# Feed-forward layer norm: reciprocal square root with a seed tensor, spread of the row scales by transposes, and an earlier hidden block in the first tensor-engine step

A Trainium2 kernel in raw Bass, reviewed for correctness before it was run.

## The reference

~~~python
import numpy as np
import jax
import jax.numpy as jnp
def _softmax(x, axis=-1):
    return jax.nn.softmax(x, axis=axis)
def _gelu(x):
    return jax.nn.gelu(x, approximate=True)
def _silu(x):
    return jax.nn.silu(x)
def _sigmoid(x):
    return jax.nn.sigmoid(x)
def _layernorm(x, axis=-1, eps=1e-05):
    m = jnp.mean(x, axis=axis, keepdims=True)
    v = jnp.var(x, axis=axis, keepdims=True)
    return (x - m) / jnp.sqrt(v + eps)
def _scatter_add(tgt, idx, src, axis=0):
    return tgt.at[idx].add(src)
def _segment_sum(src, seg, n):
    return jax.ops.segment_sum(src, seg, n)
kernel_name = 'mk_prb_d1_jaxref_r8_e626aa'
def setup_inputs(seed: int=0):
    np.random.seed(seed)
    _w = jnp.asarray
    def _L0_attn_setup():
        import jax, jax.numpy as jnp
        import numpy as np
        EMBED_DIM = 128
        NUM_HEADS = 16
        HEAD_DIM = EMBED_DIM // NUM_HEADS
        SEQ_LEN = 128
        BATCH = 4
        MAX_REL_POS = 2
        def _rel_index(length_q, length_k):
            q = jnp.arange(length_q)[:, None]
            k = jnp.arange(length_k)[None, :]
            return jnp.clip(k - q, -MAX_REL_POS, MAX_REL_POS) + MAX_REL_POS
        key = jax.random.key(seed)
        ks = jax.random.split(key, 12)
        s = 1.0 / np.sqrt(EMBED_DIM)
        x = jax.random.normal(ks[0], (BATCH, SEQ_LEN, EMBED_DIM), dtype=jnp.float32)
        W_q = jax.random.normal(ks[1], (EMBED_DIM, EMBED_DIM), dtype=jnp.float32) * s
        b_q = jnp.zeros((EMBED_DIM,), dtype=jnp.float32)
        W_k = jax.random.normal(ks[2], (EMBED_DIM, EMBED_DIM), dtype=jnp.float32) * s
        b_k = jnp.zeros((EMBED_DIM,), dtype=jnp.float32)
        W_v = jax.random.normal(ks[3], (EMBED_DIM, EMBED_DIM), dtype=jnp.float32) * s
        b_v = jnp.zeros((EMBED_DIM,), dtype=jnp.float32)
        W_o = jax.random.normal(ks[4], (EMBED_DIM, EMBED_DIM), dtype=jnp.float32) * s
        b_o = jnp.zeros((EMBED_DIM,), dtype=jnp.float32)
        lim = float(np.sqrt(6.0 / (2 * MAX_REL_POS + 1 + HEAD_DIM)))
        rel_k_table = jax.random.uniform(ks[5], (2 * MAX_REL_POS + 1, HEAD_DIM), jnp.float32, -lim, lim)
        rel_v_table = jax.random.uniform(ks[6], (2 * MAX_REL_POS + 1, HEAD_DIM), jnp.float32, -lim, lim)
        return {'x': x, 'W_q': W_q, 'b_q': b_q, 'W_k': W_k, 'b_k': b_k, 'W_v': W_v, 'b_v': b_v, 'W_o': W_o, 'b_o': b_o, 'rel_k_table': rel_k_table, 'rel_v_table': rel_v_table}
    _L0_attn_in = _L0_attn_setup()
    def _L0_ffn_setup():
        import jax, jax.numpy as jnp
        import numpy as np
        DIM = 128
        DEPTH = 6
        HEADS = 16
        DIM_HEAD = 64
        WINDOW = 32
        INNER = HEADS * DIM_HEAD
        DIM_INNER = int(DIM * 4 * 2 / 3)
        QK_SCALE = 8.0
        def shift_tokens(t):
            a, s = jnp.split(t, 2, -1)
            s = jnp.pad(s, ((0, 0), (1, 0), (0, 0)))[:, :-1]
            return jnp.concatenate([a, s], -1)
        def l2norm(t):
            return t / jnp.maximum(jnp.linalg.norm(t, axis=-1, keepdims=True), 1e-12)
        def rotate_half(x):
            x1, x2 = jnp.split(x, 2, -1)
            return jnp.concatenate([-x2, x1], -1)
        def rotary_tables(n):
            half = jnp.arange(0, DIM_HEAD, 2, dtype=jnp.float32)
            inv_freq = 1.0 / 10000.0 ** (half / DIM_HEAD)
            t = jnp.arange(n, dtype=jnp.float32)
            freqs = t[:, None] * inv_freq[None, :]
            freqs = jnp.concatenate([freqs, freqs], -1)
            base_scale = (half + 0.4 * DIM_HEAD) / (1.4 * DIM_HEAD)
            power = (t - n // 2) / (WINDOW // 2)
            scale = base_scale[None, :] ** power[:, None]
            scale = jnp.concatenate([scale, scale], -1)
            return (freqs, scale)
        def local_attention(q, k, v):
            b, h, n, d = q.shape
            w = WINDOW
            nw = n // w
            bq = q.reshape(b, h, nw, w, d)
            bk = k.reshape(b, h, nw, w, d)
            bv = v.reshape(b, h, nw, w, d)
            def look(t):
                p = jnp.pad(t, ((0, 0), (0, 0), (1, 0), (0, 0), (0, 0)))
                return jnp.concatenate([p[:, :, :nw], p[:, :, 1:]], axis=3)
            bk2, bv2 = (look(bk), look(bv))
            seq = jnp.arange(n).reshape(nw, w)
            seq_p = jnp.pad(seq, ((1, 0), (0, 0)), constant_values=-1)
            jt = jnp.concatenate([seq_p[:nw], seq_p[1:]], axis=1)
            it = seq[:, :, None]
            jb = jt[:, None, :]
            mask = (it < jb) | (it > jb + w) | (jb == -1)
            sim = jnp.einsum('bhwie,bhwje->bhwij', bq, bk2) * QK_SCALE
            sim = jnp.where(mask, -jnp.finfo(sim.dtype).max, sim)
            attn = jax.nn.softmax(sim, -1)
            out = jnp.einsum('bhwij,bhwje->bhwie', attn, bv2)
            return out.reshape(b, h, n, d)
        def attn_layer(x, Wqkv, qs, ksc, Wo):
            b, n, _ = x.shape
            qkv = x @ Wqkv
            q, k, v = jnp.split(qkv, 3, -1)
            sh = lambda t: t.reshape(b, n, HEADS, DIM_HEAD).transpose(0, 2, 1, 3)
            q, k, v = (sh(q), sh(k), sh(v))
            q = l2norm(q) * qs
            k = l2norm(k) * ksc
            freqs, scale = rotary_tables(n)
            cos, sin = (jnp.cos(freqs), jnp.sin(freqs))
            q = q * cos * scale + rotate_half(q) * sin * scale
            inv = 1.0 / scale
            k = k * cos * inv + rotate_half(k) * sin * inv
            out = local_attention(q, k, v)
            out = out.transpose(0, 2, 1, 3).reshape(b, n, INNER)
            return out @ Wo
        def ffn_layer(x, g, bln, W1, b1, W2, b2):
            mu = x.mean(-1, keepdims=True)
            var = ((x - mu) ** 2).mean(-1, keepdims=True)
            xn = (x - mu) / jnp.sqrt(var + 1e-05) * g + bln
            hg = xn @ W1 + b1
            a, gate = jnp.split(hg, 2, -1)
            return a * jax.nn.gelu(gate, approximate=False) @ W2 + b2
        key = jax.random.key(seed)
        ks = jax.random.split(key, 8)
        B, N = (2, 256)
        init = lambda k, shape: jax.random.normal(k, shape, jnp.float32) * 0.02
        return {'x': jax.random.normal(ks[0], (B, N, DIM), jnp.float32), 'Wqkv': init(ks[1], (DEPTH, DIM, 3 * INNER)), 'q_scale': jnp.ones((DEPTH, DIM_HEAD), jnp.float32), 'k_scale': jnp.ones((DEPTH, DIM_HEAD), jnp.float32), 'Wo': init(ks[2], (DEPTH, INNER, DIM)), 'ln_g': jnp.ones((DEPTH, DIM), jnp.float32), 'ln_b': jnp.zeros((DEPTH, DIM), jnp.float32), 'W1': init(ks[3], (DEPTH, DIM, 2 * DIM_INNER)), 'b1': jnp.zeros((DEPTH, 2 * DIM_INNER), jnp.float32), 'W2': init(ks[4], (DEPTH, DIM_INNER, DIM)), 'b2': jnp.zeros((DEPTH, DIM), jnp.float32)}
    _L0_ffn_in = _L0_ffn_setup()
    _d = {'L0_attn_x': _L0_attn_in['x'], 'L0_attn_W_q': _L0_attn_in['W_q'], 'L0_attn_b_q': _L0_attn_in['b_q'], 'L0_attn_W_k': _L0_attn_in['W_k'], 'L0_attn_b_k': _L0_attn_in['b_k'], 'L0_attn_W_v': _L0_attn_in['W_v'], 'L0_attn_b_v': _L0_attn_in['b_v'], 'L0_attn_W_o': _L0_attn_in['W_o'], 'L0_attn_b_o': _L0_attn_in['b_o'], 'L0_attn_rel_k_table': _L0_attn_in['rel_k_table'], 'L0_attn_rel_v_table': _L0_attn_in['rel_v_table'], 'L0_ffn_Wqkv': _L0_ffn_in['Wqkv'], 'L0_ffn_q_scale': _L0_ffn_in['q_scale'], 'L0_ffn_k_scale': _L0_ffn_in['k_scale'], 'L0_ffn_Wo': _L0_ffn_in['Wo'], 'L0_ffn_ln_g': _L0_ffn_in['ln_g'], 'L0_ffn_ln_b': _L0_ffn_in['ln_b'], 'L0_ffn_W1': _L0_ffn_in['W1'], 'L0_ffn_b1': _L0_ffn_in['b1'], 'L0_ffn_W2': _L0_ffn_in['W2'], 'L0_ffn_b2': _L0_ffn_in['b2']}
    _x0 = _d['L0_attn_x']
    _d['L0_attn_x'] = jax.random.normal(jax.random.fold_in(jax.random.key(seed), 1), (8, 512, 128), dtype=_x0.dtype)
    del _x0
    return _d
def reference(L0_attn_x, L0_attn_W_q, L0_attn_b_q, L0_attn_W_k, L0_attn_b_k, L0_attn_W_v, L0_attn_b_v, L0_attn_W_o, L0_attn_b_o, L0_attn_rel_k_table, L0_attn_rel_v_table, L0_ffn_Wqkv, L0_ffn_q_scale, L0_ffn_k_scale, L0_ffn_Wo, L0_ffn_ln_g, L0_ffn_ln_b, L0_ffn_W1, L0_ffn_b1, L0_ffn_W2, L0_ffn_b2):
    def _L0_attn_ref(x, W_q, b_q, W_k, b_k, W_v, b_v, W_o, b_o, rel_k_table, rel_v_table):
        import jax, jax.numpy as jnp
        import numpy as np
        EMBED_DIM = 128
        NUM_HEADS = 16
        HEAD_DIM = EMBED_DIM // NUM_HEADS
        SEQ_LEN = 128
        BATCH = 4
        MAX_REL_POS = 2
        def _rel_index(length_q, length_k):
            q = jnp.arange(length_q)[:, None]
            k = jnp.arange(length_k)[None, :]
            return jnp.clip(k - q, -MAX_REL_POS, MAX_REL_POS) + MAX_REL_POS
        B, S, E = x.shape
        H, D = (NUM_HEADS, HEAD_DIM)
        scale = jnp.sqrt(jnp.asarray(D, x.dtype))
        Q = x @ W_q + b_q
        K = x @ W_k + b_k
        V = x @ W_v + b_v
        Qh = Q.reshape(B, S, H, D).transpose(0, 2, 1, 3)
        Kh = K.reshape(B, S, H, D).transpose(0, 2, 1, 3)
        Vh = V.reshape(B, S, H, D).transpose(0, 2, 1, 3)
        scores = jnp.einsum('bhqd,bhkd->bhqk', Qh, Kh)
        idx = _rel_index(S, S)
        rel_k = rel_k_table[idx]
        scores = (scores + jnp.einsum('bhqd,qkd->bhqk', Qh, rel_k)) / scale
        causal = jnp.tril(jnp.ones((S, S), dtype=bool))
        scores = jnp.where(causal[None, None], scores, jnp.asarray(-1000000000.0, scores.dtype))
        attn = jax.nn.softmax(scores, axis=-1)
        out = jnp.einsum('bhqk,bhkd->bhqd', attn, Vh)
        rel_v = rel_v_table[idx]
        out = out + jnp.einsum('bhqk,qkd->bhqd', attn, rel_v)
        out = out.transpose(0, 2, 1, 3).reshape(B, S, E)
        return out @ W_o + b_o
    def _L0_ffn_ref(x, Wqkv, q_scale, k_scale, Wo, ln_g, ln_b, W1, b1, W2, b2):
        import jax, jax.numpy as jnp
        import numpy as np
        DIM = 128
        DEPTH = 6
        HEADS = 16
        DIM_HEAD = 64
        WINDOW = 32
        INNER = HEADS * DIM_HEAD
        DIM_INNER = int(DIM * 4 * 2 / 3)
        QK_SCALE = 8.0
        def shift_tokens(t):
            a, s = jnp.split(t, 2, -1)
            s = jnp.pad(s, ((0, 0), (1, 0), (0, 0)))[:, :-1]
            return jnp.concatenate([a, s], -1)
        def l2norm(t):
            return t / jnp.maximum(jnp.linalg.norm(t, axis=-1, keepdims=True), 1e-12)
        def rotate_half(x):
            x1, x2 = jnp.split(x, 2, -1)
            return jnp.concatenate([-x2, x1], -1)
        def rotary_tables(n):
            half = jnp.arange(0, DIM_HEAD, 2, dtype=jnp.float32)
            inv_freq = 1.0 / 10000.0 ** (half / DIM_HEAD)
            t = jnp.arange(n, dtype=jnp.float32)
            freqs = t[:, None] * inv_freq[None, :]
            freqs = jnp.concatenate([freqs, freqs], -1)
            base_scale = (half + 0.4 * DIM_HEAD) / (1.4 * DIM_HEAD)
            power = (t - n // 2) / (WINDOW // 2)
            scale = base_scale[None, :] ** power[:, None]
            scale = jnp.concatenate([scale, scale], -1)
            return (freqs, scale)
        def local_attention(q, k, v):
            b, h, n, d = q.shape
            w = WINDOW
            nw = n // w
            bq = q.reshape(b, h, nw, w, d)
            bk = k.reshape(b, h, nw, w, d)
            bv = v.reshape(b, h, nw, w, d)
            def look(t):
                p = jnp.pad(t, ((0, 0), (0, 0), (1, 0), (0, 0), (0, 0)))
                return jnp.concatenate([p[:, :, :nw], p[:, :, 1:]], axis=3)
            bk2, bv2 = (look(bk), look(bv))
            seq = jnp.arange(n).reshape(nw, w)
            seq_p = jnp.pad(seq, ((1, 0), (0, 0)), constant_values=-1)
            jt = jnp.concatenate([seq_p[:nw], seq_p[1:]], axis=1)
            it = seq[:, :, None]
            jb = jt[:, None, :]
            mask = (it < jb) | (it > jb + w) | (jb == -1)
            sim = jnp.einsum('bhwie,bhwje->bhwij', bq, bk2) * QK_SCALE
            sim = jnp.where(mask, -jnp.finfo(sim.dtype).max, sim)
            attn = jax.nn.softmax(sim, -1)
            out = jnp.einsum('bhwij,bhwje->bhwie', attn, bv2)
            return out.reshape(b, h, n, d)
        def attn_layer(x, Wqkv, qs, ksc, Wo):
            b, n, _ = x.shape
            qkv = x @ Wqkv
            q, k, v = jnp.split(qkv, 3, -1)
            sh = lambda t: t.reshape(b, n, HEADS, DIM_HEAD).transpose(0, 2, 1, 3)
            q, k, v = (sh(q), sh(k), sh(v))
            q = l2norm(q) * qs
            k = l2norm(k) * ksc
            freqs, scale = rotary_tables(n)
            cos, sin = (jnp.cos(freqs), jnp.sin(freqs))
            q = q * cos * scale + rotate_half(q) * sin * scale
            inv = 1.0 / scale
            k = k * cos * inv + rotate_half(k) * sin * inv
            out = local_attention(q, k, v)
            out = out.transpose(0, 2, 1, 3).reshape(b, n, INNER)
            return out @ Wo
        def ffn_layer(x, g, bln, W1, b1, W2, b2):
            mu = x.mean(-1, keepdims=True)
            var = ((x - mu) ** 2).mean(-1, keepdims=True)
            xn = (x - mu) / jnp.sqrt(var + 1e-05) * g + bln
            hg = xn @ W1 + b1
            a, gate = jnp.split(hg, 2, -1)
            return a * jax.nn.gelu(gate, approximate=False) @ W2 + b2
        for i in range(DEPTH):
            x = attn_layer(shift_tokens(x), Wqkv[i], q_scale[i], k_scale[i], Wo[i]) + x
            x = ffn_layer(shift_tokens(x), ln_g[i], ln_b[i], W1[i], b1[i], W2[i], b2[i]) + x
        return x
    x = L0_attn_x
    xn = _layernorm(x, axis=-1)
    x = x + _L0_attn_ref(xn, L0_attn_W_q, L0_attn_b_q, L0_attn_W_k, L0_attn_b_k, L0_attn_W_v, L0_attn_b_v, L0_attn_W_o, L0_attn_b_o, L0_attn_rel_k_table, L0_attn_rel_v_table) + _L0_ffn_ref(xn, L0_ffn_Wqkv, L0_ffn_q_scale, L0_ffn_k_scale, L0_ffn_Wo, L0_ffn_ln_g, L0_ffn_ln_b, L0_ffn_W1, L0_ffn_b1, L0_ffn_W2, L0_ffn_b2)
    return x
_drawn_inputs = setup_inputs
def setup_inputs(seed=0):
    import zlib
    import numpy as np
    out = dict(_drawn_inputs(seed))
    spreads = {'L0_attn_b_q': (0.0, 2.0),
     'L0_attn_b_k': (0.0, 2.0),
     'L0_attn_b_v': (0.0, 0.466),
     'L0_attn_b_o': (0.0, 0.482),
     'L0_ffn_q_scale': (1.0, 0.6),
     'L0_ffn_k_scale': (1.0, 0.6),
     'L0_ffn_ln_g': (1.0, 0.6),
     'L0_ffn_ln_b': (0.0, 0.8),
     'L0_ffn_b1': (0.0, 0.8),
     'L0_ffn_b2': (0.0, 0.1)}
    factors = {'L0_attn_rel_k_table': 3.393, 'L0_ffn_W1': 3.701, 'L0_ffn_W2': 3.635}
    for name, (base, spread) in spreads.items():
        noise = np.random.default_rng([zlib.crc32(name.encode()), seed]).standard_normal(out[name].shape)
        drawn = base * np.exp(spread * noise) if base else spread * noise
        out[name] = jnp.asarray(drawn.astype(out[name].dtype))
    for name, factor in factors.items():
        out[name] = (out[name] * factor).astype(out[name].dtype)
    return out
~~~

## The kernel before

This version passed the check below.

Parts that the change does not touch are left out, as marked.

~~~python
from contextlib import ExitStack
import numpy as np
import concourse.bass as bass
from concourse import mybir
from concourse.alu_op_type import AluOpType as ALU
F32 = mybir.dt.float32
F32R = mybir.dt.float32r
BF16 = mybir.dt.bfloat16
I32 = mybir.dt.int32
ACT = mybir.ActivationFunctionType
X = mybir.AxisListType.X
P = 128
B, N, D = 8, 512, 128
TPS = N // P
H = 16
HA = D // H
HB = 64
INNER = H * HB
W = 32
NW = P // W
PAIRS = H // 2
LAYERS = 6
FF = int(D * 4 * 2 / 3)
FC = [(0, 128), (128, 128), (256, FF - 256)]
MASKED = -1.0e30
SCALE_A = float(np.float32(1.0) / np.sqrt(np.float32(HA)))
RSQRT_SEED = float(0x5F3759DF)
HB1 = HB + 1
MAX_ROW, SHUT_ROW = 3 * HA, 3 * HA + 1
C_ID = 0
C_ROPE = C_ID + P
C_MQ = C_ROPE + 4 * TPS * HB
C_MQ0 = C_MQ + 2 * W
C_FAR = C_MQ0 + 2 * W
C_FART = C_FAR + P
C_SEL = C_FART + P
C_NEAR = C_SEL + P
C_PART = C_NEAR + H
C_ONE = C_PART + 4
C_SHUT = C_ONE + 2
NCONST = C_SHUT + 1
# ... lines 42 to 78 left out
def bc(ap, where, n):
    ap = ap.unsqueeze(where)
    return ap.broadcast_to([n if i == where else m for i, m in enumerate(ap.shape)])
def rsqrt_steps(eng, sem, count, y, x, half_x, tmp, steps=3):
    def step(instruction):
        nonlocal count
        count = count + 1
        instruction.then_inc(sem, 1)
    step(eng.tensor_scalar(y.bitcast(I32), x.bitcast(I32), 1, None, ALU.arith_shift_right))
    eng.wait_ge(sem, count)
    step(eng.tensor_scalar(y.bitcast(I32), y.bitcast(I32), -1.0, RSQRT_SEED, ALU.mult, ALU.add))
    step(eng.tensor_scalar(half_x, x, -0.5, None, ALU.mult))
    for _ in range(steps):
        eng.wait_ge(sem, count)
        step(eng.tensor_tensor(tmp, y, y, ALU.mult))
        eng.wait_ge(sem, count)
        step(eng.tensor_tensor(tmp, tmp, half_x, ALU.mult))
        eng.wait_ge(sem, count)
        step(eng.scalar_tensor_tensor(y, tmp, 1.5, y, ALU.add, ALU.mult))
def rsqrt_refine(pool, sem, count, y, half_x, tmp, three_halves, steps):
    def step(instruction):
        nonlocal count
        count = count + 1
        instruction.then_inc(sem, 1)
    for n in range(steps):
        if n:
            pool.wait_ge(sem, count)
        step(pool.tensor_tensor(tmp, y, y, ALU.mult))
        pool.wait_ge(sem, count)
        step(pool.tensor_tensor(tmp, tmp, half_x, ALU.mult))
        pool.wait_ge(sem, count)
        step(pool.tensor_tensor(tmp, tmp, three_halves, ALU.add))
        pool.wait_ge(sem, count)
        step(pool.tensor_tensor(y, y, tmp, ALU.mult))
RSQRT_OPS = 3 + 3 * 3
PARAMS = {}
for name, columns in (("w_pad", 2 * H * 4 * HA), ("w_all", 3 * D), ("wo", D), ("bias", 4 * D), ("rel", 2 * 3 * HA),
                      ("b_pad", 2 * (H // 4)), ("r_pad", 1)):
    end = max((place.stop for place in PARAMS.values()), default=0)
    PARAMS[name] = slice(end, end + columns)
NPARAMS = PARAMS["r_pad"].stop
def parameters(Wq, bq, Wk, bk, Wv, bv, Wo, bo, rel_k, rel_v):
    G = 4
    p = np.zeros((P, NPARAMS), np.float32)
    copies = [np.broadcast_to(w.reshape(D, H, 1, HA), (D, H, 4, HA)).reshape(D, -1) for w in (Wq, Wk)]
    p[:, PARAMS["w_pad"]] = np.concatenate(copies, 1)
    p[:, PARAMS["w_all"]] = np.concatenate((Wq, Wk, Wv), 1)
    p[:, PARAMS["wo"]] = Wo
# ... lines 127 to 130 left out
    p[:, PARAMS["r_pad"]] = np.tile(rel_k[0], P // HA)[:, None]
    return p
def relative_attention(nc, x, const, params, state, total, rank):
    with ExitStack() as ctx:
        sb = lambda n, s, d=F32: ctx.enter_context(nc.sbuf_tensor(n, s, d))
        sem = lambda n: ctx.enter_context(nc.semaphore(n))
        G = 4
        NG = H // G
        GROUPS = B * NG
        PIECES = 5
        TILES = (0, 3, 1, 2)
        JOINS = 1 + G
        PLACE = {qt: i for i, qt in enumerate(TILES)}
        KEYS_AT = (0, 5 * P, 8 * P, 4 * P)
        NT = B * TPS
# ... lines 146 to 187 left out
        SL = ctx.enter_context(nc.psum_tensor("a_SL", [P, 3, 2, 512], F32))
        O = ctx.enter_context(nc.psum_tensor("a_O", [P, 512], F32))
        M = ctx.enter_context(nc.psum_tensor("a_M", [P, 512], F32))
# ... lines 191 to 298 left out
        def _(pool):
# ... lines 300 to 318 left out
            def near_products(s):
# ... lines 320 to 323 left out
                for i in range(2):
                    pool.tensor_tensor(prod[:, i, :, :], near[:, s % 2, :, 0, :], near[:, s % 2, :, 1 + 2 * i, :],
                                       ALU.mult).then_inc(prods, 1)
            def near_values(s):
                pool.wait_ge(p01_ready, s + 1)
                if s:
                    pool.wait_ge(fin, 4 * s)
                for i in range(2):
                    pool.tensor_tensor(per_tile_head(pv_near[:, i, :, :]), per_tile_head(near[:, s % 2, :, 2 + 2 * i, :]),
                                       bc(p01[:, i, :, :], 3, HA), ALU.mult).then_inc(pool_chain, 1)
                pool.tensor_tensor(p_sum[:], p01[:, 0, :, :], p01[:, 1, :, :], ALU.add).then_inc(pool_chain, 1)
                pool.wait_ge(pool_chain, 4 * s + 2)
                pool.tensor_tensor(pv_near[:, 0, :, :], pv_near[:, 0, :, :], pv_near[:, 1, :, :], ALU.add).then_inc(pool_chain, 1)
            pool.memset(rank["mean_w"][:], 1.0 / D).then_inc(const_made, 1)
            pool.memset(xT[:, 0:1], 0.0).then_inc(made, 1)
            pool.memset(va[:, :, :, :, HA:HA + 1].rearrange("p a t h c -> p (a t h) c"), 1.0).then_inc(made, 1)
            pool.memset(va[:, :, :, :, HA + 1:].rearrange("p a t h c -> p (a t h) c"), 0.0).then_inc(made, 1)
            pool.wait_ge(const_in, 16)
            pool.tensor_copy(rank["id_bf"][:], rank["const"][:, C_ID:C_ID + P]).then_inc(const_made, 1)
# ... lines 343 to 349 left out
            pool.tensor_tensor(per_head(far_v_bias), per_head(far_v_bias), bc(rel[:, 1, 0, :], 1, H),
                               ALU.add).then_inc(bias_made, 1)
            pool.tensor_tensor(b_pad[:, 1, :], b_pad[:, 1, :], r_pad[:].broadcast_to([P, NG]), ALU.add).then_inc(bias_made, 1)
            pool.wait_ge(bias_made, 7)
            pool.tensor_tensor(b_low[:], b_pad[:], bc(part[:, 0:2], 2, NG), ALU.mult).then_inc(bias_made, 1)
            pool.wait_ge(bias_made, 8)
            pool.tensor_tensor(b_low[:], b_low[:], bc(rank["const"][:, C_ONE:C_ONE + 2], 2, NG), ALU.add).then_inc(bias_made, 1)
            pool.tensor_tensor(b_pad[:], b_pad[:], bc(part[:, 2:4], 2, NG), ALU.mult).then_inc(bias_made, 1)
            keep_state(0)
            pool.wait_ge(filled_in, 2 + G)
# ... lines 360 to 380 left out
        def _(pe):
# ... lines 382 to 387 left out
            def project(y, i):
# ... lines 389 to 393 left out
                pe.matmul(bank(me, 0), w_pad[:, i, G * g:G * (g + 1), :, :].rearrange("p h r d -> p (h r d)"),
                          xT[:, 1:N + 1], start=True, stop=True).then_inc(filled(me), 1)
            def near_terms(s, qt):
                me = ("near", s, qt)
# ... lines 398 to 620 left out
        def _(dve):
# ... lines 622 to 644 left out
            def near_scores(s):
# ... lines 646 to 652 left out
                dve.wait_ge(sm_ready, 3 * s + 2)
                dve.tensor_scalar(sm[:], sm[:], -1.0, None, ALU.mult).then_inc(sm_ready, 1)
            def negate_maxima(y):
                s, g = divmod(y, NG)
# ... lines 657 to 664 left out
                dve.scalar_tensor_tensor(neg[:, :, :, MAX_ROW], maxima[:, y % 2, :, 3:7].rearrange("p g t -> p t g"), -1.0, sm[:, :, heads],
                                         ALU.mult, ALU.min).then_inc(neg_made, 1)
                dve.wait_ge(neg_made, y + 1)
                if s and g == 0:
# ... lines 669 to 677 left out
            def normalize(s):
# ... lines 679 to 691 left out
                dve.wait_ge(fin, 4 * s + 3)
                dve.tensor_tensor(per_tile_head(on[:]), per_tile_head(on[:]), bc(rden[:], 3, HA), ALU.mult).then_inc(fin, 1)
            def add_output(s):
                wait_m_filled(dve, ("y", s))
                dve.wait_ge(xo_made, s + 1)
                dve.tensor_tensor(total[:, s, :, :], M[:].rearrange("p (t d) -> p t d", t=TPS), xo[:], ALU.add).then_inc(m_used, 1)
            def norm(first, last, chained):
                for i in range(first, last):
                    if i % TPS == 0:
                        dve.wait_ge(x_in[i // TPS], 16)
                    dve.bn_stats(stats[:, i, :], tiles[:, i, :]).then_inc(stats_made, 1)
                dve.wait_ge(stats_made, last)
                for i in range(first, last):
                    dve.bn_aggr(mv[:, i, :], stats[:, i, :]).then_inc(mv_made, 1)
                dve.wait_ge(mv_made, last)
                now = slice(first, last)
                dve.tensor_scalar(var[:, now], mv[:, now, 1], 1e-5, None, ALU.add).then_inc(chain, 1)
                dve.wait_ge(chain, chained + 1)
                rsqrt_steps(dve, chain, chained + 1, rstd[:, now], var[:, now], half_x[:, now], rstd_tmp[:, now])
                dve.wait_ge(chain, chained + 1 + RSQRT_OPS)
                for i in range(first, last):
                    dve.tensor_scalar(tiles[:, i, :], tiles[:, i, :], mv[:, i, 0:1], rstd[:, i:i + 1],
                                      ALU.subtract, ALU.mult).then_inc(norm_made, 1)
            dve.memset(kT[:].rearrange("p n g c -> p (n g c)").bitcast(F32), 0.0).then_inc(filled_in, 1)
            norm(0, TPS, 0)
# ... lines 717 to 719 left out
            for r in range(G):
                rows = slice(32 * r, 32 * (r + 1))
                dve.tensor_copy(kT[rows, :, r, 0], rank["const"][rows, C_SHUT:C_SHUT + 1].broadcast_to([32, NG])).then_inc(filled_in, 1)
            dve.wait_ge(filled_in, 2 + G)
            dve.wait_ge(bias_made, 10)
# ... lines 725 to 752 left out
def windowed_layers(nc, Wqkv, qs, ks, Wout, ln_g, ln_b, W1, b1, W2, b2, state, total, rank, out):
    with ExitStack() as ctx:
        sb = lambda n, s, d=F32: ctx.enter_context(nc.sbuf_tensor(n, s, d))
        sem = lambda n: ctx.enter_context(nc.semaphore(n))
        VALUES = 3
# ... lines 758 to 782 left out
        e = shared[:, 0, :].rearrange("p (j r k) -> p j r k", j=PAIRS, r=2)
        pw = shared[:, 1, :].rearrange("p (j r k) -> p j r k", j=PAIRS, r=2)
        pT = shared[:, 2, :].rearrange("p (j q) -> p j q", j=PAIRS)
        hT = shared[:].rearrange("p a (b n) -> p (a b) n", b=2).rearrange("p (a j) n -> p a j n", a=2)
        rden = sb("rden", [P, 2, PAIRS])
        on = sb("on", [P, PAIRS, 2, HB])
        oT = sb("oT", [P, PAIRS, P])
        credit = sb("credit", [P, 48])
        zeros = sb("zeros", [P, PAIRS, W])
        fsf = sb("fsf", [P, 2, N + 1])
        cen, sqf = t2[:, 0, :].rearrange("p (a n) -> p a n", a=2), t2[:, 1, :].rearrange("p (a n) -> p a n", a=2)
        var, rstd = sb("f_var", [P, 2 * TPS]), sb("f_rstd", [P, 2 * TPS])
        half_v, f_tmp = sb("f_half", [P, 2 * TPS]), sb("f_tmp", [P, 2 * TPS])
        fh, fl = sb("fh", [P, 2, N], F32R), sb("fl", [P, 2, N], F32R)
        gel = sb("gel", [P, 2, N])
        PS = ctx.enter_context(nc.psum_tensor("PS", [P, 8, 512], F32))
        ident = rank["const"][:, C_ID:C_ID + P]
        mask_bf, mean_w = rank["mask_bf"], rank["mean_w"]
        sel_bf = mask_bf[:, C_SEL - C_MQ:C_SEL - C_MQ + P]
        mask_q = {t: mask_bf[:, 2 * W * (t == 0):2 * W * (t == 0) + 2 * W] for t in range(TPS)}
        RN_OPS = RSQRT_OPS + 1
        MORE_STEPS = 2
        RN_MORE = 4 * MORE_STEPS
        CREDIT = 4
        FFW_IN = 16 * (1 + 3 * 3 + 2 + 1)
        VS_IN = 16 * 8
        THIRDS = (2, 1, 0)
        def placed(par, w):
            return ((0, None, 1, 2), (0, 1, 2, None))[par][w]
        made = sem("made")
        raw_in = [sem(f"raw_in_{n}") for n in "qkv"]
        wout_in, scale_in, ffw_in = sem("wout_in"), sem("scale_in"), sem("ffw_in")
        vs_in = [sem("vs_in0"), sem("vs_in1")]
# ... lines 816 to 857 left out
        CLOSING, LAST = [1, 2], [2]
        OPENING = ((2, 0, 2), (1, 0, 3), (1, 1, 2), (0, 0, 3), (0, 1, 2), (2, 1, 3))
# ... lines 860 to 892 left out
        def last_projected(eng, lay):
            eng.wait_ge(v_mm, 2 * (lay * (B * TPS) + CREDIT))
        def feed_forward(eng, step):
            for i in range(B // 2):
                step(i, i + 1 if i + 1 < B // 2 else None)
        @block.sync
        def _(sp):
# ... lines 900 to 911 left out
            def load_ffn(lay):
                sp.dma_start(w1_raw[:], W1[bass.ds(lay, 1), :, :].rearrange("a c n -> (a c) n")).then_inc(ffw_in, 16)
                for j, (o, w) in enumerate(FC):
                    sp.dma_start(w2[0:w, j, :], W2[bass.ds(lay, 1), o:o + w, :].rearrange("a c n -> (a c) n")).then_inc(ffw_in, 16)
                    for i in range(2):
                        sp.dma_start(b1c[0:w, i, j:j + 1],
                                     b1[bass.ds(lay, 1), FF * i + o:FF * i + o + w].rearrange("a c -> c a"),
                                     allow_slow_non_contiguous=True).then_inc(ffw_in, 16)
                for i, v in enumerate((ln_g, ln_b)):
                    sp.dma_start(gbc[:, i:i + 1], v[bass.ds(lay, 1), :].rearrange("a c -> c a"),
                                 allow_slow_non_contiguous=True).then_inc(ffw_in, 16)
                sp.dma_start(b2c[:], b2[bass.ds(lay, 1), :].rearrange("a c -> c a"),
                             allow_slow_non_contiguous=True).then_inc(ffw_in, 16)
            def layer(lay, prefetch):
                def slot(lay, s, t, ages):
                    T = number(lay, s, t)
# ... lines 928 to 941 left out
                    if isinstance(s, int) and (s, t) == (0, 2):
                        sp.wait_ge(ffn_done, lay * B + B)
                        load_ffn(lay)
                attention(sp, lay, slot)
                sp.wait_ge(qt_mm, 2 * (lay * (B * TPS) + B * TPS + CREDIT))
                sp.wait_ge(kt_mm, 2 * (lay * (B * TPS) + B * TPS + CREDIT))
                if prefetch:
                    load_attention(lay + 1)
                    sp.wait_ge(y_mm, lay * (B * TPS) + B * TPS + CREDIT)
                    load_out(lay + 1)
            load_attention(0)
            load_out(0)
            sp.wait_ge(made, 6)
            with sp.Fori(0, LAYERS - 1) as lay:
                layer(lay, True)
            layer(LAYERS - 1, False)
            for s in range(B):
                sp.wait_ge(totaled, s + 1)
                sp.dma_start(out[s].rearrange("(t p) d -> p t d", p=P), total[:, s, :, :]).then_inc(out_done, 16)
            sp.wait_ge(out_done, 16 * B)
        @block.gpsimd
        def _(pool):
            pool.memset(zeros[:], 0.0).then_inc(made, 1)
            pool.memset(va[:], 1.0).then_inc(made, 1)
            pool.memset(fsf[:, :, 0:1], 0.0).then_inc(made, 1)
            pool.memset(kT[:], 0.0).then_inc(made, 1)
            pool.memset(b1c[:], 0.0).then_inc(made, 1)
            pool.memset(halves3[:], 1.5).then_inc(made, 1)
            pool.wait_ge(made, 6)
            def scale_rope(lay):
                pool.wait_ge(scale_in, 96 * lay + 96)
                pool.wait_ge(rk_made, 2 * (lay * (B * TPS) + CREDIT))
                pool.wait_ge(rq_made, 2 * (lay * (B * TPS) + CREDIT))
                for i in range(4):
                    pool.tensor_tensor(rope[:, i, :, :],
                                       rank["const"][:, C_ROPE + i * TPS * HB:C_ROPE + (i + 1) * TPS * HB].rearrange("p (t d) -> p t d", t=TPS),
                                       bc(qk_scale[:, i, :], 1, TPS), ALU.mult).then_inc(rope_made, 1)
            def rope_and_scale(lay, s, t):
                T = number(lay, s, t)
                mine = t1[:, t % 2, :, :]
                def add(i, roped, done):
                    pool.wait_ge(roped, at(T, 0, 2, 2))
                    pool.tensor_tensor(mine[:, i, :], mine[:, i, :], t2[:, i, :], ALU.add).then_inc(done, 1)
                def scale(i, added, done):
                    pool.wait_ge(added, at(T, 0, 1, 1))
                    h = mine[:, i, :].rearrange("p (h d) -> p h d", h=H)
                    pool.tensor_tensor(h, h, bc(rn[:, H * i:H * (i + 1)], 2, HB), ALU.mult).then_inc(done, 1)
                add(1, rk_made, addk_made)
                add(0, rq_made, addq_made)
# ... lines 991 to 1000 left out
            def layer(lay, follows):
                def norm(i):
                    for a in range(2):
                        pool.wait_ge(cen_made, lay * B + i * 2 + a + 3)
                        pool.tensor_tensor(sqf[:, a, :], cen[:, a, :], cen[:, a, :], ALU.mult).then_inc(sqf_made, 1)
                def slot(lay, s, t, ages):
                    T = number(lay, s, t)
# ... lines 1008 to 1019 left out
                attention(pool, lay, slot)
                def step(old, new):
                    if new is not None:
                        norm(new)
# ... lines 1024 to 1042 left out
        def _(pe):
# ... lines 1044 to 1051 left out
            def turn(bank, source, done):
                for j in range(4):
                    last = pe.transpose(PS[:, bank, P * j:P * (j + 1)], source(j), ident)
                last.then_inc(done, 1)
            def score_pairs(t, pairs):
                for pair in pairs:
# ... lines 1058 to 1065 left out
            def mix_values(s, t, c, done):
                for pair in range(4 * c, 4 * (c + 1)):
                    for par in range(2):
                        rows = slice(2 * W * par, 2 * W * (par + 1))
                        for w in range(NW):
                            k = placed(par, w)
                            v = va[rows, room(s, t), par, pair, :] if k is None else vs[rows, t % 2, k, pair, :]
                            last = pe.matmul(PS[W * w:W * (w + 1), (0, 2)[c] + par, HB1 * (pair % 4):HB1 * (pair % 4 + 1)],
                                             pT[rows, pair, W * w:W * (w + 1)], v, start=True, stop=True,
                                             skip_group_check=True)
                last.then_inc(done, 1)
            def slot(lay, s, t, ages):
                T = number(lay, s, t)
# ... lines 1079 to 1180 left out
                if mix:
                    pe.wait_ge(oT_made, at(T, 2, 2, 2))
                    for pair in range(PAIRS):
                        last = pe.matmul(PS[:, y_at, 0:P], w_out[:, pair, :], oT[:, pair, :],
                                         start=(pair == 0), stop=(pair == PAIRS - 1))
                    last.then_inc(y_mm, 1)
                if score:
                    score_half(1).then_inc(s_mm, 1)
            def opening(lay, n):
                T = number(lay, 0, 0)
# ... lines 1191 to 1204 left out
            def mean(lay, i, a, bank):
                pe.wait_ge(fsf_made, 2 * (lay * B + i * 2 + a) + 2)
                pe.matmul(PS[:, bank, :], mean_w[:], fsf[:, a, 0:N], start=True, stop=True).then_inc(mean_mm, 1)
            def variance(lay, i, a, bank):
                pe.wait_ge(sqf_made, lay * B + i * 2 + a + 1)
                for t in range(TPS):
                    last = pe.matmul(PS[:, bank, TPS * a + t:TPS * a + t + 1], sqf[:, a, P * t:P * (t + 1)], mean_w[:, 0:1],
                                     start=True, stop=True, skip_group_check=True)
                last.then_inc(var_mm, 1)
            def spread(lay, i, a, bank):
                pe.wait_ge(f_chain, (lay * (B // 2) + i + 1) * RN_OPS)
                for t in range(TPS):
                    last = pe.matmul(PS[:, bank, P * t:P * (t + 1)], rstd[:, TPS * a + t:TPS * a + t + 1].broadcast_to([P, P]),
                                     ident, start=True, stop=True, skip_group_check=True)
                last.then_inc(rb_mm, 1)
            def hidden(lay, i, a, j):
                U = lay * B + i * 2 + a
                o, w = FC[j]
                if j == 0:
                    pe.wait_ge(fl_made, U + 1)
                for k, (sem_read, done) in enumerate(((gel_made, g_mm), (h_made, a_mm))):
                    bank = 4 + (6 * a + 2 * j + k) % 4
                    pe.wait_ge(sem_read, 3 * U + j + 1)
                    cols = slice(FF * (1 - k) + o, FF * (1 - k) + o + w)
                    split_matmul(PS[0:w, bank, :], w1_hi[:, cols], w1_lo[:, cols], fh[:, a, :], fl[:, a, :]).then_inc(done, 1)
            def output(lay, i, a):
                U = lay * B + i * 2 + a
                pe.wait_ge(ffn_done, U + B - 1)
                pe.wait_ge(h_made, 3 * U + 5)
                for j, (o, w) in enumerate(FC):
                    last = pe.matmul(PS[:, a, :], w2[0:w, j, :], hT[0:w, a, j, :], start=(j == 0), stop=(j == 2))
                last.then_inc(y2_mm, 1)
            def feed(lay, follows):
                def open_next(n):
                    if follows:
                        opening(lay + 1, n)
                def both(stage, new, banks):
                    if new is not None:
                        for a in range(2):
                            stage(lay, new, a, banks[a])
                def step(old, new):
                    if old == 0:
                        hidden(lay, 0, 1, 0)
                        pe.wait_ge(attn_done, lay * (B * TPS) + B * TPS + TPS)
                        both(mean, new, (2, 3))
                    elif new is None:
                        for n, (a, j) in enumerate(((0, 0), (0, 1), (0, 2), (1, 0))):
                            hidden(lay, old, a, j)
                            open_next(n)
                    else:
                        hidden(lay, old, 0, 0)
                        hidden(lay, old, 0, 1)
                        pe.wait_ge(fl_made, lay * B + old * 2 + 2)
                        both(mean, new, (2, 3))
                        hidden(lay, old, 0, 2)
                        hidden(lay, old, 1, 0)
                    both(variance, new, (2, 2))
                    output(lay, old, 0)
                    if new is None:
                        open_next(4)
                    hidden(lay, old, 1, 1)
                    if new is None:
                        open_next(5)
                    hidden(lay, old, 1, 2)
                    both(spread, new, (2, 3))
                    output(lay, old, 1)
                feed_forward(pe, step)
            pe.wait_ge(made, 6)
            def layer(lay, follows):
                pe.wait_ge(wout_in, 16 * lay + 16)
                attention(pe, lay, slot)
                feed(lay, follows)
            for n in range(len(OPENING)):
                opening(0, n)
            with pe.Fori(0, LAYERS - 1) as lay:
                layer(lay, True)
            layer(LAYERS - 1, False)
            for s in range(B):
                pe.wait_ge(ffn_done, LAYERS * B + s + 1)
                if s >= 4:
                    pe.wait_ge(totaled, s - 3)
                for t in range(TPS):
                    last = pe.transpose(PS[:, 2 + s % 4, P * t:P * (t + 1)], state[:, s, 1 + P * t:1 + P * (t + 1)], ident)
                last.then_inc(out_mm, 1)
        @block.scalar
        def _(act):
# ... lines 1291 to 1313 left out
            def square(T, i, c, bank, projected, done):
                act.wait_ge(projected, at(T, 0, 2, c + 1))
                act.wait_ge(ss_made, at(T, 1, 2, i + 1))
                act.activation(sq[:, i, 512 * c:512 * (c + 1)], PS[:, bank, :], ACT.Square).then_inc(done, 1)
            def values(lay, s, t, c, bank):
                T = number(lay, s, t)
# ... lines 1320 to 1323 left out
                copy(va[:, room(s, t), :, 4 * c:4 * (c + 1), 0:HB],
                     PS[:, bank, :].rearrange("p (j r d) -> p r j d", j=4, r=2)).then_inc(v_made, 1)
            def opening(lay, n):
                i, c, bank = OPENING[n]
# ... lines 1328 to 1331 left out
            def slot(lay, s, t, ages):
                T = number(lay, s, t)
# ... lines 1334 to 1339 left out
                def pairs(buffer, c, bank, done):
                    copy(buffer[:, 4 * c:4 * (c + 1), :], PS[:, bank, :].rearrange("p (j q) -> p j q", j=4)).then_inc(done, 1)
                def turned_weights(c):
                    act.wait_ge(pv_mm, at(T, 3, 2, c + 1))
                    act.wait_ge(pt_mm, at(T, 2, 2, c + 1))
                    pairs(pT, c, 2 + c, pT_made)
                def turned_k(c):
# ... lines 1347 to 1349 left out
                    copy(kT[:, 1 - p, 4 * c:4 * (c + 1), W:],
                         PS[:, c, :].rearrange("p (j q) -> p j q", j=4)).then_inc(kT_made, 1)
                def turned_q(c):
                    act.wait_ge(s_mm, at(T, 2, 1, 1))
# ... lines 1354 to 1405 left out
            def gate(lay, i, a, j):
                o, w = FC[j]
                C = (lay * B + i * 2 + a) * 3 + j
# ... lines 1409 to 1412 left out
            def feed(lay, follows):
                def step(old, new):
                    if old and new is not None:
                        shift(lay, new)
# ... lines 1417 to 1422 left out
                            if follows and new is None:
                                opening(lay + 1, 3 * a + j)
                        if follows and 2 * old + a < 3:
                            high_part(lay + 1, THIRDS[2 * old + a])
                feed_forward(act, step)
                if follows:
                    act.preload_act_table_set("natural_log_exp_and_others")
                    seed(number(lay + 1, 0, 0))
                    split_half(lay + 1, 0, 1)
            def layer(lay, follows):
                attention(act, lay, slot)
                feed(lay, follows)
            act.wait_ge(made, 6)
            copy(credit[:, 47:48], zeros[:, 0, 0:1]).then_inc(gel_made, 2)
            act.preload_act_table_set("natural_log_exp_and_others")
            high_part(0, THIRDS[0])
            split_half(0, 0, 0)
            for i in THIRDS[1:]:
                high_part(0, i)
            for n in range(len(OPENING)):
                opening(0, n)
            seed(0)
            split_half(0, 0, 1)
            with act.Fori(0, LAYERS - 1) as lay:
                layer(lay, True)
            layer(LAYERS - 1, False)
        @block.vector
        def _(dve):
            def center(lay, i, a, bank):
                U = lay * B + i * 2 + a
                dve.wait_ge(fsf_made, 2 * U + 2)
                dve.wait_ge(mean_mm, U + 1)
                dve.tensor_tensor(cen[:, a, :], fsf[:, a, 0:N], PS[:, bank, :], ALU.subtract).then_inc(cen_made, 1)
            def deviations(lay, i, bank):
                V = lay * (B // 2) + i
                dve.wait_ge(var_mm, lay * B + i * 2 + 2)
                dve.tensor_scalar(var[:], PS[:, bank, 0:2 * TPS], 1e-5, None, ALU.add).then_inc(f_chain, 1)
                dve.wait_ge(f_chain, V * RN_OPS + 1)
                rsqrt_steps(dve, f_chain, V * RN_OPS + 1, rstd[:], var[:], half_v[:], f_tmp[:])
            def norm(lay, i, a, bank):
                U = lay * B + i * 2 + a
                dve.wait_ge(rb_mm, U + 1)
                dve.wait_ge(ffw_in, FFW_IN * lay + FFW_IN)
                dve.tensor_tensor(cen[:, a, :], cen[:, a, :], PS[:, bank, :], ALU.mult).then_inc(xn_made, 1)
                dve.wait_ge(xn_made, 2 * U + 1)
                dve.tensor_scalar(cen[:, a, :], cen[:, a, :], gbc[:, 0:1], gbc[:, 1:2], ALU.mult, ALU.add).then_inc(xn_made, 1)
                dve.wait_ge(xn_made, 2 * U + 2)
                dve.tensor_copy(fh[:, a, :], cen[:, a, :]).then_inc(fh_made, 1)
                dve.wait_ge(fh_made, U + 1)
                dve.tensor_tensor(fl[:, a, :], cen[:, a, :], fh[:, a, :].bitcast(F32), ALU.subtract).then_inc(fl_made, 1)
            def swapped(a):
                return bass.AP(a.tensor, a.offset + 32, [list(a.ap[0]), [64, 8], [-32, 2], [1, 32]])
            def rope_half(T, t, i, c, bank, squared, turned, added, done):
# ... lines 1476 to 1483 left out
                dve.tensor_tensor(o2.rearrange("p h (a d) -> p h a d", a=2), swapped(PS[:, bank, :]),
                                  bc(rope[:, 2 * i + 1, t, :].rearrange("p (a d) -> p a d", a=2), 1, 8),
                                  ALU.mult).then_inc(done, 1)
            def square_sum(T, i, squared):
                dve.wait_ge(squared, at(T, 0, 2, 2))
                dve.tensor_reduce(ss[:, H * i:H * (i + 1)], sq[:, i, :].rearrange("p (h d) -> p h d", h=H),
                                  X, ALU.add).then_inc(ss_made, 1)
            def half_squares(T):
                dve.wait_ge(ss_made, at(T, 0, 2, 2))
                dve.wait_ge(kn_made, at(T, 1, 1, 1))
                dve.tensor_scalar(half_ss[:], ss[:], 1e-24, -0.5, ALU.max, ALU.mult).then_inc(half_made, 1)
            def opening(lay, n):
                T = number(lay, 0, 0)
# ... lines 1497 to 1508 left out
            def slot(lay, s, t, ages):
                T = number(lay, s, t)
                s2, tile2 = before(s, t, 2)
                closing, ending = list(ages) == CLOSING, list(ages) == LAST
                if 2 in ages:
                    dve.wait_ge(s_mm, at(T, 2, 1, 1))
                    dve.tensor_reduce(m[:].rearrange("p r j -> p (r j)"),
                                      PS[:, 2:4, :].rearrange("p r (j k) -> p (r j) k", j=PAIRS), X, ALU.max).then_inc(m_made, 1)
                    dve.wait_ge(m_made, T - 1)
                    for c in range(2):
# ... lines 1519 to 1533 left out
                if 2 in ages:
                    for c in range(2):
# ... lines 1536 to 1544 left out
                        dve.tensor_tensor(on[:, js, :, :].rearrange("p j r d -> p r j d"), o[:, :, :, 0:HB],
                                          bc(rden[:, :, js], 3, HB), ALU.mult).then_inc(on_made, 1)
                if 0 in ages:
                    rope_half(T, t, 0, 1, 7, sqq_made, qt_mm, addq_made, rq_made)
# ... lines 1549 to 1554 left out
                if 2 in ages:
                    dve.wait_ge(y_mm, at(T, 2, 1, 1))
                    dve.wait_ge(ffn_done, lay * B + s2 + 1)
                    now = state[:, bass.ds(s2, 1), 1 + P * tile2:1 + P * (tile2 + 1)]
                    dve.tensor_tensor(now, PS[:, 2 if ending else 4, 0:P].unsqueeze(1), now, ALU.add).then_inc(attn_done, 1)
                if ending:
                    hidden(lay, 0, 0, 2)
            def hidden(lay, i, a, j):
                U = lay * B + i * 2 + a
# ... lines 1564 to 1566 left out
                dve.scalar_tensor_tensor(hT[0:w, a, j, :], PS[0:w, 4 + (6 * a + 2 * j + 1) % 4, :],
                                         b1c[0:w, 0, j:j + 1], gel[0:w, (3 * a + j) % 2, :],
                                         ALU.add, ALU.mult).then_inc(h_made, 1)
            def feed(lay, follows):
                def open_next(n):
                    if follows:
                        opening(lay + 1, n)
                def finish(i, a):
                    U = lay * B + i * 2 + a
# ... lines 1576 to 1578 left out
                    now = state[:, bass.ds(i * 2 + a, 1), 1:N + 1].rearrange("p a n -> p (a n)")
                    dve.scalar_tensor_tensor(now, PS[:, a, :], b2c[:, 0:1], now, ALU.add, ALU.add).then_inc(ffn_done, 1)
                def step(old, new):
                    if old:
                        hidden(lay, old, 0, 0)
# ... lines 1584 to 1603 left out
                    open_next(3)
                    finish(old, 0)
                    hidden(lay, old, 1, 1)
                    open_next(4)
                    hidden(lay, old, 1, 2)
                    if follows:
                        lengths(number(lay + 1, 0, 0))
                    finish(old, 1)
                feed_forward(dve, lambda old, new: last_step(old) if new is None else step(old, new))
            def layer(lay, follows):
                attention(dve, lay, slot)
                feed(lay, follows)
            dve.wait_ge(made, 6)
            tile_counts = ((v_mm, 2), (pv_mm, 2), (attn_done, 1), (oT_made, 2), (on_made, 2), (y_mm, 1), (ot_mm, 2),
                           (qt_mm, 2), (kt_mm, 2), (k_mm, 2), (q_mm, 2), (sqq_made, 2), (sqk_made, 2), (rq_made, 2),
                           (rk_made, 2), (addq_made, 1), (addk_made, 1), (ss_made, 2), (qn_made, 1), (kn_made, 1),
                           (carried, 1), (qT_made, 2), (kT_made, 2), (v_made, 2), (s_mm, 1), (e_made, 2), (pw_made, 2),
                           (pt_mm, 2), (pT_made, 2))
            for i, (target, n) in enumerate(((cen_made, 2), (h_made, 2), (ffn_done, B))):
                dve.memset(credit[:, i:i + 1], 0.0).then_inc(target, n)
            for i, (target, n) in enumerate(tile_counts):
                dve.memset(credit[:, 3 + i:4 + i], 0.0).then_inc(target, CREDIT * n)
            for n, i in enumerate(THIRDS):
                dve.wait_ge(hi_made, n + 1)
                dve.tensor_tensor(w_lo[:, third(i)], w_raw[:, third(i)], w_hi[:, third(i)].bitcast(F32),
# ... lines 1629 to 1641 left out
def build(nc, x, Wqkv, qs, ks, Wout, ln_g, ln_b, W1, b1, W2, b2, const, params, out):
    with ExitStack() as ctx:
        sb = lambda n, s, d=F32: ctx.enter_context(nc.sbuf_tensor(n, s, d))
# ... lines 1645 to 1650 left out
_PARAMS = ["L0_attn_" + n for n in ("W_q", "b_q", "W_k", "b_k", "W_v", "b_v", "W_o", "b_o", "rel_k_table", "rel_v_table")]
_INS = ["L0_attn_x"] + ["L0_ffn_" + n for n in (
    "Wqkv", "q_scale", "k_scale", "Wo", "ln_g", "ln_b", "W1", "b1", "W2", "b2")]
def kernel(**inputs):
# ... lines 1655 to 1661 left out
    for name, a in laid_out.items():
        arrays["in_" + name] = a
        args.append(nc.dram_tensor("in_" + name, a.shape, mybir.dt.from_np(a.dtype), kind="ExternalInput").ap())
    args.append(nc.dram_tensor("out_0", (B, N, D), F32, kind="ExternalOutput").ap())
# ... lines 1666 to 1668 left out
~~~

## The change

The change shortens the critical path of the feed-forward layer norm. A constant tensor of seeds lets one `scalar_tensor_tensor` form the reciprocal-square-root seed, and -0.5 is folded into the Newton step, so the chain falls from 13 counted instructions to 11. The row scales are spread over the partitions by transposes of a broadcast column in place of fp32 matmuls. In the first step of each layer the tensor engine computes hidden block (1, 1) while it would otherwise wait for the squares of the next pair.

~~~diff
--- before.py
+++ after.py
@@ -110,8 +110,22 @@
         step(pool.tensor_tensor(tmp, tmp, three_halves, ALU.add))
         pool.wait_ge(sem, count)
         step(pool.tensor_tensor(y, y, tmp, ALU.mult))
 RSQRT_OPS = 3 + 3 * 3
+def rsqrt_beside(eng, sem, count, y, x, seeds, tmp, steps=3):
+    def step(instruction):
+        nonlocal count
+        count = count + 1
+        instruction.then_inc(sem, 1)
+    step(eng.scalar_tensor_tensor(y.bitcast(I32), x.bitcast(I32), -0.5, seeds, ALU.mult, ALU.add))
+    for _ in range(steps):
+        eng.wait_ge(sem, count)
+        step(eng.tensor_tensor(tmp, y, y, ALU.mult))
+        eng.wait_ge(sem, count)
+        step(eng.scalar_tensor_tensor(tmp, tmp, -0.5, x, ALU.mult, ALU.mult))
+        eng.wait_ge(sem, count)
+        step(eng.scalar_tensor_tensor(y, tmp, 1.5, y, ALU.add, ALU.mult))
+RSQRT_BESIDE_OPS = 1 + 3 * 3
 PARAMS = {}
 for name, columns in (("w_pad", 2 * H * 4 * HA), ("w_all", 3 * D), ("wo", D), ("bias", 4 * D), ("rel", 2 * 3 * HA),
                       ("b_pad", 2 * (H // 4)), ("r_pad", 1)):
     end = max((place.stop for place in PARAMS.values()), default=0)
@@ -791,17 +805,18 @@
         zeros = sb("zeros", [P, PAIRS, W])
         fsf = sb("fsf", [P, 2, N + 1])
         cen, sqf = t2[:, 0, :].rearrange("p (a n) -> p a n", a=2), t2[:, 1, :].rearrange("p (a n) -> p a n", a=2)
         var, rstd = sb("f_var", [P, 2 * TPS]), sb("f_rstd", [P, 2 * TPS])
-        half_v, f_tmp = sb("f_half", [P, 2 * TPS]), sb("f_tmp", [P, 2 * TPS])
+        f_tmp = sb("f_tmp", [P, 2 * TPS])
+        seeds = sb("seeds", [P, 2 * TPS], I32)
         fh, fl = sb("fh", [P, 2, N], F32R), sb("fl", [P, 2, N], F32R)
         gel = sb("gel", [P, 2, N])
         PS = ctx.enter_context(nc.psum_tensor("PS", [P, 8, 512], F32))
         ident = rank["const"][:, C_ID:C_ID + P]
         mask_bf, mean_w = rank["mask_bf"], rank["mean_w"]
         sel_bf = mask_bf[:, C_SEL - C_MQ:C_SEL - C_MQ + P]
         mask_q = {t: mask_bf[:, 2 * W * (t == 0):2 * W * (t == 0) + 2 * W] for t in range(TPS)}
-        RN_OPS = RSQRT_OPS + 1
+        RN_OPS = RSQRT_BESIDE_OPS + 1
         MORE_STEPS = 2
         RN_MORE = 4 * MORE_STEPS
         CREDIT = 4
         FFW_IN = 16 * (1 + 3 * 3 + 2 + 1)
@@ -950,9 +965,9 @@
                     sp.wait_ge(y_mm, lay * (B * TPS) + B * TPS + CREDIT)
                     load_out(lay + 1)
             load_attention(0)
             load_out(0)
-            sp.wait_ge(made, 6)
+            sp.wait_ge(made, 7)
             with sp.Fori(0, LAYERS - 1) as lay:
                 layer(lay, True)
             layer(LAYERS - 1, False)
             for s in range(B):
@@ -966,9 +981,10 @@
             pool.memset(fsf[:, :, 0:1], 0.0).then_inc(made, 1)
             pool.memset(kT[:], 0.0).then_inc(made, 1)
             pool.memset(b1c[:], 0.0).then_inc(made, 1)
             pool.memset(halves3[:], 1.5).then_inc(made, 1)
-            pool.wait_ge(made, 6)
+            pool.memset(seeds[:], int(RSQRT_SEED)).then_inc(made, 1)
+            pool.wait_ge(made, 7)
             def scale_rope(lay):
                 pool.wait_ge(scale_in, 96 * lay + 96)
                 pool.wait_ge(rk_made, 2 * (lay * (B * TPS) + CREDIT))
                 pool.wait_ge(rq_made, 2 * (lay * (B * TPS) + CREDIT))
@@ -1213,10 +1229,10 @@
                 last.then_inc(var_mm, 1)
             def spread(lay, i, a, bank):
                 pe.wait_ge(f_chain, (lay * (B // 2) + i + 1) * RN_OPS)
                 for t in range(TPS):
-                    last = pe.matmul(PS[:, bank, P * t:P * (t + 1)], rstd[:, TPS * a + t:TPS * a + t + 1].broadcast_to([P, P]),
-                                     ident, start=True, stop=True, skip_group_check=True)
+                    last = pe.transpose(PS[:, bank, P * t:P * (t + 1)],
+                                        rstd[:, TPS * a + t:TPS * a + t + 1].broadcast_to([P, P]), ident)
                 last.then_inc(rb_mm, 1)
             def hidden(lay, i, a, j):
                 U = lay * B + i * 2 + a
                 o, w = FC[j]
@@ -1246,8 +1262,9 @@
                     if old == 0:
                         hidden(lay, 0, 1, 0)
                         pe.wait_ge(attn_done, lay * (B * TPS) + B * TPS + TPS)
                         both(mean, new, (2, 3))
+                        hidden(lay, 0, 1, 1)
                     elif new is None:
                         for n, (a, j) in enumerate(((0, 0), (0, 1), (0, 2), (1, 0))):
                             hidden(lay, old, a, j)
                             open_next(n)
@@ -1261,16 +1278,17 @@
                     both(variance, new, (2, 2))
                     output(lay, old, 0)
                     if new is None:
                         open_next(4)
-                    hidden(lay, old, 1, 1)
+                    if old:
+                        hidden(lay, old, 1, 1)
                     if new is None:
                         open_next(5)
                     hidden(lay, old, 1, 2)
                     both(spread, new, (2, 3))
                     output(lay, old, 1)
                 feed_forward(pe, step)
-            pe.wait_ge(made, 6)
+            pe.wait_ge(made, 7)
             def layer(lay, follows):
                 pe.wait_ge(wout_in, 16 * lay + 16)
                 attention(pe, lay, slot)
                 feed(lay, follows)
@@ -1431,9 +1449,9 @@
                     split_half(lay + 1, 0, 1)
             def layer(lay, follows):
                 attention(act, lay, slot)
                 feed(lay, follows)
-            act.wait_ge(made, 6)
+            act.wait_ge(made, 7)
             copy(credit[:, 47:48], zeros[:, 0, 0:1]).then_inc(gel_made, 2)
             act.preload_act_table_set("natural_log_exp_and_others")
             high_part(0, THIRDS[0])
             split_half(0, 0, 0)
@@ -1457,9 +1475,9 @@
                 V = lay * (B // 2) + i
                 dve.wait_ge(var_mm, lay * B + i * 2 + 2)
                 dve.tensor_scalar(var[:], PS[:, bank, 0:2 * TPS], 1e-5, None, ALU.add).then_inc(f_chain, 1)
                 dve.wait_ge(f_chain, V * RN_OPS + 1)
-                rsqrt_steps(dve, f_chain, V * RN_OPS + 1, rstd[:], var[:], half_v[:], f_tmp[:])
+                rsqrt_beside(dve, f_chain, V * RN_OPS + 1, rstd[:], var[:], seeds[:], f_tmp[:])
             def norm(lay, i, a, bank):
                 U = lay * B + i * 2 + a
                 dve.wait_ge(rb_mm, U + 1)
                 dve.wait_ge(ffw_in, FFW_IN * lay + FFW_IN)
@@ -1612,9 +1630,9 @@
                 feed_forward(dve, lambda old, new: last_step(old) if new is None else step(old, new))
             def layer(lay, follows):
                 attention(dve, lay, slot)
                 feed(lay, follows)
-            dve.wait_ge(made, 6)
+            dve.wait_ge(made, 7)
             tile_counts = ((v_mm, 2), (pv_mm, 2), (attn_done, 1), (oT_made, 2), (on_made, 2), (y_mm, 1), (ot_mm, 2),
                            (qt_mm, 2), (kt_mm, 2), (k_mm, 2), (q_mm, 2), (sqq_made, 2), (sqk_made, 2), (rq_made, 2),
                            (rk_made, 2), (addq_made, 1), (addk_made, 1), (ss_made, 2), (qn_made, 1), (kn_made, 1),
                            (carried, 1), (qT_made, 2), (kT_made, 2), (v_made, 2), (s_mm, 1), (e_made, 2), (pw_made, 2),
~~~

## The check

The check is the build for the chip, then a run in the instruction-level simulator with its race detector on. The run must end, and the outputs must be finite and agree with the reference within bounds. The ways it can end:

A. it passes
B. a data race: two accesses to the same memory (SBUF, PSUM or DRAM) that nothing orders, a PSUM bank conflict among them
C. a semaphore race: a wait that different increments can meet, or an increment or clear that is not ordered with a wait and can change what the wait sees
D. deadlock or hang: instructions wait on each other for ever, whether the build finds the cycle, the simulator stops, or the run times out
E. NaN or inf turns up in an output or on the way
F. wrong values: finite, but they differ from the reference by more than the check allows
G. a read of memory that was never written or still holds another tile's data, or an access out of bounds
H. the build refuses the kernel: no space, an operand or instruction that the hardware rules do not allow, or a check of the builder such as low-precision accumulation
I. the chip stops the program with an error

## The review, before the run

**`f_chain` counts.** `deviations` increments once for `var`. `rsqrt_beside` then increments 1 + 3·3 = 10 times, so a pair costs 11. `RN_OPS = RSQRT_BESIDE_OPS + 1` is also 11. `spread` waits for `(lay * (B // 2) + i + 1) * RN_OPS`, which is exactly the final `y`. Only the vector engine is seen to increment it. `norm` in the other attention still uses `rsqrt_steps` with `RSQRT_OPS`, and both are unchanged.

**Hazards inside the chain.** A wait stands before every instruction that reads a previous result. `tmp` is rewritten only after the wait that covers the `y` update that read it. `rstd` is rewritten one pair later, after `norm` has waited on `rb_mm`, so the tensor engine has read it. `var` is last read before the final wait of the chain. Safe.

**`seeds` and `made`.** The Pool engine now makes seven memsets with seven increments. All five engines wait for 7, including the vector engine before any `deviations`. `seeds` takes the 32 bytes per partition that `f_half` gave up. No visible use of `half_v` remains.

**Seed numerics.** The instruction computes `int(x) * -0.5 + seed` in fp32 and converts to int32. For x near 1 that is about -0.53e9 + 1.597e9 = 1.065e9, well inside int32. Fp32 rounding moves it by tens of units, where one binade is 2^23, so the seed stays near 3.4% error. Three Newton steps give about 1.7e-3, then 5e-6, then fp32 rounding. `(y*y)*-0.5*x` followed by `(tmp + 1.5)*y` is the right step. The Trainium skill's page on DVE scalar operands says an instruction immediate is fp32 whatever the other dtype, so -0.5 is not truncated.

**Transposes in `spread`.** The old product gave out[m, n] = Σ rstd[k]·I[k, n] = rstd[n]. The transpose of the broadcast gives in[n, m] = rstd[n], the same layout. Input and output are both fp32. Four transposes into one bank already occur in `turn` and in the closing transposes, without a group flag. `deviations` reads the variance columns of bank 2 before `f_chain` advances, and the transposes wait for that.

**The moved `hidden(lay, 0, 1, 1)`.** This is the deadlock candidate. With U = 8·lay + 1 and j = 1, it waits for `gel_made` and `h_made` ≥ 24·lay + 5. After the credit of 2, that means blocks 0, 1 and 2 of the pair are gated and multiplied. The vector engine runs `hidden(lay, 0, 0, 2)` at the end of its `ending` slot, before `feed`. That call needs only tensor-engine work issued in the slots and the matching gate. None of it depends on the next pair's `variance` or `output(lay, 0, 0)`, so no cycle forms. `output` already needed the same `h_made` value.

**Banks of the moved block.** 4 + (6 + 2 + k) % 4 gives 4 and 5. Block (0, 0, 2) used them last, and the two waits release them. Block (1, 0) holds 6 and 7, the means hold 2 and 3, and the outputs hold 0 and 1.

**Order of blocks.** `g_mm` and `a_mm` still rise as (1,0), (1,1), (1,2). `if old:` skips the block exactly once, for step 0. Step 3 with `new is None` still runs it.

**Shared storage.** `hT[:, 1, 1]` lies over `pT`. The vector engine writes it only after the block's `a_mm`, which follows `mix_values` in tensor-engine order and the `attn_done` wait. `fh` and `fl` are rewritten only after `spread`, which still follows block (1, 2).

**Least trust.** `pool.memset(seeds[:], int(RSQRT_SEED))` and the int32 `scalar_tensor_tensor` deserve the least. The first depends on the constant being stored as an integer value, the second on the builder taking integer tensors with a fractional immediate. The previous code already did int32 `mult` and `add` through `tensor_scalar`, which makes refusal unlikely.

Chances: A 0.86, B 0.02, C 0.01, D 0.03, E 0.01, F 0.03, G 0.01, H 0.03, I 0.00.

Forecast: A

## The result

The version passed the check. It also gave the right result on a Trainium2 chip.

## Which parts matter

Each of these was run through the same check:

- the change without its part at lines 970 to 1218 (from `pool.wait_ge(made, 6)`) of the kernel before: deadlocked ("DeadlockException: Deadlock detected! / simulate(): machine quiescent with 5 timeline(s) still parked — deadlock: /   core 0 I-10397: parked on SemWait { wait: SyncWait { sync_type: semaphore, id: 141, ant_name: Some("made"), wait_mode: sem_ge_imm, wait_value: Some(7), wait_reg: None }, receive_overhead_ns: 12 }")
- the change without its part at lines 1272 to 1435 (from `pe.wait_ge(made, 6)`) of the kernel before: passed the check

## Why

**`made` and `seeds`: one run settles that the threshold needs its increment.** Pool's six memsets stand first in its block, each with `.then_inc(made, 1)`. The change adds `pool.memset(seeds[:], int(RSQRT_SEED)).then_inc(made, 1)` as the seventh. The other engines wait for 7 near the start of their own blocks, as in `dve.wait_ge(made, 7)`.

One run left out the part at lines 970 to 1218, and so the memset, while the other engines still waited for 7. Six increments come first in Pool's code, and the code shown has no seventh on the `made` of `windowed_layers`. The later waits on `made` for 7 then never end. The tool printed a wait on `made` with `wait_value: Some(7)` and reported five parked timelines, of which it printed one.

That part also holds the transposes in `spread`. A kernel that stops on `made` says nothing about them.

**The 7 on the tensor and scalar engines is not needed by this check.** The run that put `pe.wait_ge(made, 6)` and `act.wait_ge(made, 6)` back passed. In the code shown only Pool writes `seeds` and only the vector engine reads it, through `rsqrt_beside`. A wait that orders the pair is `dve.wait_ge(made, 7)`. Lowering that one is not run.

**`f_chain`.** A pair counts one increment for `var` and 1 + 3·3 in `rsqrt_beside`, which is 11. `RN_OPS = RSQRT_BESIDE_OPS + 1` is 11, and `spread` waits for a multiple of it.

Had `RN_OPS` stayed at 13, `deviations` of the first pair would end at 11 and `spread` would wait for 13. The next increments need the next pair's `variance`, which the tensor engine issues after this `spread`, so both would park (not run).

**The seed and the Newton step.** The seed is `int(x) * -0.5 + seed`. For x near 1 this is about 1.065e9, inside int32, and rounding costs tens of units against a binade of 2^23. The steps compute `y*y`, then `tmp * -0.5 * x`, then `(tmp + 1.5) * y`, which is the usual iteration.

The tensor is declared `I32` and filled with an integer. A float fill read as an integer would lower the seed by about 0.28e9, some 33 binades, and three steps could not recover it (not run).

**The transposes.** The old product gave `rstd[n]` in every row, and the transpose of the broadcast column gives the same layout. Input and output are fp32. Four transposes into one bank already stand in `turn`, which passed before the change.

**The moved `hidden(lay, 0, 1, 1)`.** With U = 8·lay + 1 and j = 1 it waits for 24·lay + 5 on `gel_made` and `h_made`. Both start with a credit of 2, so three blocks of this layer must be done: (0,0), (0,1) and (0,2).

The vector engine runs `hidden(lay, 0, 0, 2)` at the end of its attention slots, before `feed`, so in its code order that call stands before its share of the work that the moved block now precedes. The waits of that call and the scalar engine's gate for the block are in lines left out; that they close no cycle rests on the pass. Banks 4 and 5 were last held by block (0,2), which the same waits release. `output(lay, 0, 0)` already asked for the same `h_made` value.

The guard `if old:` keeps step 0 to one such block. Without it `g_mm` and `a_mm` would count it twice, and later waits on them could pass a block early (not run).

**Not settled.** No run isolates the transposes, the new seed chain or the moved block. They are known to hold only together, from the pass and the right result on the chip. Whether the change saves time is not shown.

## On a chip

The result states that this version also gave the right result on a Trainium2 chip, so agreement there is measured and does not rest on the simulator alone. The integer seed arithmetic rests on the Trainium skill's VectorE page, which says integer operands are converted to fp32 and are exact only below 2^24; the code tolerates the rounding because the seed is only a first guess. Nothing shown says how many chip runs were made or how fast they were.

## The review in hindsight

The forecast of a pass was right, and much of what it rested on was counting. The review added up "1 + 3·3 = 10" and one more for `var`, and set 11 against `RN_OPS`. It matched "seven memsets with seven increments" to the waits. It worked the moved block's threshold out as 24·lay + 5 and subtracted the credit of 2 to find which blocks had to be finished.

The first part-left-out run bears out the second count: with the seventh memset gone, the wait for 7 on `made` hangs.

The review noted that all five engines wait for 7 but did not ask which of them need it. Nothing in the code shown reads `seeds` on the tensor or scalar engine, and the second run passed the check with 6 on both. There the six old memsets stand before the new one on the same engine. This costs the forecast nothing.

The place it trusted least, the integer memset and the integer `scalar_tensor_tensor` with a fractional immediate, turned out sound. It gave a reason from the code: the earlier chain already ran int32 `mult` and `add` through `tensor_scalar`.

## What to carry to other kernels

When a new constant raises the threshold of a start-up semaphore, count the increments against every wait: the run without the new memset hung on `made`. Then ask which engines touch the new data, since the run with two engines left at the old threshold still passed. Before leaving a wait at the old threshold, check whether the new increment could arrive ahead of an old one; here it comes last, from the same engine. When a left-out part bundles several edits and the run stops at the first of them, take nothing from it about the others.
